# A change to a kernel

A Trainium2 kernel in raw Bass. Each change is traced through the code before it is run; then its result is given, and at the end why.

## The inputs

The reference program's inputs, by name, type and shape:

~~~text
x: float32 [4, 256, 256]
itok_BxS_13_99985: int32 [4, 256]
ctx_2048: float32 [4, 256, 256]
L0_attn_Wq1: float32 [256, 128]
L0_attn_Wq2: float32 [128, 512]
L0_attn_Wk1: float32 [256, 128]
L0_attn_Wk2: float32 [128, 512]
L0_attn_Wv: float32 [256, 512]
L0_attn_Wo: float32 [512, 256]
L0_attn_norm_w: float32 [512]
L0_ffn_weight: float32 [256, 256]
L0_ffn_bias: float32 [256]
L1_attn_w_project: float32 [768, 256]
L1_attn_w_out: float32 [256, 256]
L1_xattn_ln_w: float32 [256]
L1_xattn_ln_b: float32 [256]
L1_xattn_wq: float32 [2048, 256]
L1_xattn_wq_scale: float32 []
L1_xattn_q_in_scale: float32 [256]
L1_xattn_wqx: float32 [2048, 256]
L1_xattn_wqx_scale: float32 []
L1_xattn_qx_in_scale: float32 [256]
L1_xattn_wk: float32 [1024, 256]
L1_xattn_wk_scale: float32 []
L1_xattn_k_in_scale: float32 [256]
L1_xattn_wv: float32 [1024, 256]
L1_xattn_wv_scale: float32 []
L1_xattn_v_in_scale: float32 [256]
L1_xattn_w_kv_x: float32 [2048, 256]
L1_xattn_qln_w: float32 [128]
L1_xattn_qln_b: float32 [128]
L1_xattn_kln_w: float32 [128]
L1_xattn_kln_b: float32 [128]
L1_xattn_qxln_w: float32 [128]
L1_xattn_qxln_b: float32 [128]
L1_xattn_kxln_w: float32 [128]
L1_xattn_kxln_b: float32 [128]
L1_xattn_wproj: float32 [256, 4096]
L1_xattn_proj_w_scale: float32 []
L1_xattn_proj_in_scale: float32 []
L1_xattn_proj_smooth: float32 [4096]
L1_ffn_w_router: float32 [256, 128]
L1_ffn_w_gate: float32 [256, 1024]
L1_ffn_w_up: float32 [256, 1024]
L1_ffn_w_down: float32 [128, 256]
L1_ffn_amplitudes: float32 [128, 8, 2]
L1_ffn_expert_scale: float32 [128]
L1_ffn_shared_w_gate: float32 [256, 256]
L1_ffn_shared_w_up: float32 [256, 256]
L1_ffn_shared_w_down: float32 [256, 256]
~~~

## The kernel

This version passes the check below. Parts that the changes do not touch are left out, as marked.

~~~python
from contextlib import ExitStack
import numpy as np
import concourse.bass as bass
from concourse import mybir
F32 = mybir.dt.float32
F32R = mybir.dt.float32r
BF16 = mybir.dt.bfloat16
I32 = mybir.dt.int32
U16 = mybir.dt.uint16
U32 = mybir.dt.uint32
ALU = mybir.AluOpType
ACT = mybir.ActivationFunctionType
AX = mybir.AxisListType
P = 128
B, S, D = 4, 256, 256
KD = D // P
HALF = 2 * S
HT = HALF // P
# ... lines 19 to 22 left out
G, HPG, HD = 8, 2, 128
# ... lines 24 to 33 left out
class Order:
    def __init__(self, eng, sem, base=0):
        self.eng, self.sem, self.base, self.n = eng, sem, base, 0
# ... lines 37 to 39 left out
    def wait(self):
        self.eng.wait_ge(self.sem, self.base + self.n)
# ... lines 42 to 61 left out
KINDS = ("q", "qx", "k", "v")
# ... lines 63 to 67 left out
class Fills:
# ... lines 69 to 72 left out
    def plan(self, bank, name):
        self.place[name] = (bank, self.had[bank])
        self.had[bank] += 1
    def claim(self, pe, name):
        bank, before = self.place[name]
# ... lines 78 to 84 left out
    def wait_full(self, eng, name):
        bank, before = self.place[name]
        eng.wait_ge(self.full[bank], before + 1)
        return bank
    def drain(self, ins, name):
        ins.then_inc(self.drained[self.place[name][0]], 1)
    def wait_drained(self, eng, name):
        bank, before = self.place[name]
        eng.wait_ge(self.drained[bank], before + 1)
# ... lines 94 to 96 left out
STEPS = 2 * NG
LN_STAGES = ("R", "H", "T", "C", "Q1", "Q2", "M")
C_SPLIT = {3: "x", 4: "q", 5: "k", 6: "v"}
# ... lines 100 to 130 stand in the diff
            f.plan(FILL_BANKS[j], ("slot", o.n, j))
# ... lines 132 to 150 stand in the diff
        fill(OUT, OUT + 1)
    if o.scores:
        fill(*range(SCORES, SCORES + 4))
W_COLS = {0: (0, 256), 1: (256, 256), 2: (512, 128), 3: (640, 128)}
CENTRED = (0, 1, 2, 4)
def plan_mixed(f):
    at = 0
    def take(*names):
        nonlocal at
        for name in names:
            f.plan(at % 4, name)
# ... lines 162 to 190 left out
def plan_front(f):
    ring, at = list(range(8)), 0
# ... lines 193 to 219 left out
    ring, at = list(range(4)), 0
# ... lines 221 to 234 left out
    ring, at = list(range(4)), 0
    take(*[("S", 0, n) for n in range(HG)])
    turns = 0
    def turn(*names):
        nonlocal turns
        for name in names:
            f.plan(4 + turns % 2, name)
            turns += 1
    for i in range(STEPS + 1):
# ... lines 244 to 249 left out
        for h in range(2):
            if h == 1 and i == 0:
                turn(("xT", "T", 1, 0), ("xT", "T", 1, 1))
            if h == 1 and i == 1:
                turn(("Yt", 1, 0), ("Yt", 1, 1))
            if h == 1 and i in C_SPLIT:
                what = C_SPLIT[i]
                turn(*[("xT", "C", 1, k) if what == "x" else (what, 1, k) for k in range(2)])
            if h == 0 and i == OUT_STEP:
                turn(("Yc", h, 0), ("Yc", h, 1))
# ... lines 260 to 266 stand in the diff
            f.plan(6 + (i - 1) // 2 % 2, ("O", (i - 1) // 2))
    for o in SLOTS[:ITEMS + 2]:
        plan_slot(f, o)
    plan_mixed(f)
def front_stage(nc, c, a):
    with Stage(nc) as st:
        fills = Fills(st.sem, 8)
# ... lines 274 to 285 left out
        normed = [st.sem(f"normed{h}") for h in both]
# ... lines 287 to 292 left out
        scaled_kind, rounded, split_kind = st.sem("scaled_kind"), st.sem("rounded"), st.sem("split_kind")
        raw_loaded, late_loaded, hi_ready = st.sem("raw_loaded"), st.sem("late_loaded"), st.sem("hi_ready")
        raw_p_loaded = st.sem("raw_p_loaded")
        proj_read, rstd_ready, negated = st.sem("proj_read"), st.sem("rstd_ready"), st.sem("negated")
        probs_laid = st.sem("probs_laid")
# ... lines 298 to 300 left out
        base = (0, 18)
        x = [c.x_all[:, h] for h in both]
        xn, xT = c.xn, c.xT
# ... lines 304 to 307 left out
        kv = [c.work[:, b + 8:b + 10, :] for b in base]
        state = [c.work[:, b + 10:b + 12, :] for b in base]
        gate = [c.work[:, b + 12:b + 16, :] for b in base]
        square = [[c.work[:, n, :] for n in (b + 16, b + 17, 40, 41)] for b in base]
        hT = [c.work[:, b + 2:b + 6, :] for b in base]
        opening = [c.work[:, b + 6:b + 8, :] for b in base]
        gate2 = [c.work[:, b + 8:b + 10, :] for b in base]
        qT = [c.work[:, b:b + 4, :] for b in base]
        kT = [c.work[:, b + 4:b + 6, :] for b in base]
        v_tok = [c.work[:, b + 6:b + 10, :].rearrange("p (e a) (b n) -> p e (a b) n", e=2, b=2) for b in base]
# ... lines 318 to 325 stand in the diff
        tern = c.work[:, 37:39, :].rearrange("p s (r i) -> p s r i", r=2)
        wq = [a[f"L1_xattn_{n}"].rearrange("(g r p) i -> g p r i", r=HPG, p=P) for n in ("wq", "wqx")]
        wkv = [a[f"L1_xattn_{n}"].rearrange("(g p) i -> g p i", p=P) for n in ("wk", "wv")]
        wkvx = a["L1_xattn_w_kv_x"].rearrange("(s g p) i -> s g p i", s=2, p=P)
        wproj = a["L1_xattn_wproj"].rearrange("(o p) (s g n) -> o g p s n", p=P, s=2, g=G)
        LOADS, P_LOADS = 6, 2
# ... lines 332 to 366 left out
        with nc.Block() as block:
            @block.sync
            def _(sp):
                def whole(w):
                    return a[w].rearrange("(k p) n -> p k n", p=P)
                sp.dma_start(x[0], c.x_in[0]).then_inc(x_loaded[0], 16)
                sp.dma_start(c.tok_rows[:], c.tok_in).then_inc(token_loaded, 16)
                sp.dma_start(c.w_q1, whole("L0_attn_Wq1")).then_inc(w1_loaded, 16)
                sp.dma_start(c.w_k1, whole("L0_attn_Wk1")).then_inc(w1_loaded, 16)
                sp.dma_start(raw[:, 0:4], a["ctx_2048"].rearrange("e (r p) i -> p e r i", p=P)).then_inc(ctx_loaded, 16)
                sp.dma_start(c.w_q2, a["L0_attn_Wq2"]).then_inc(w2_loaded, 16)
                sp.dma_start(c.w_k2, a["L0_attn_Wk2"]).then_inc(w2_loaded, 16)
                sp.dma_start(c.w_v, whole("L0_attn_Wv")).then_inc(w2_loaded, 16)
                sp.dma_start(x[1], c.x_in[1]).then_inc(x_loaded[1], 16)
                sp.dma_start(raw_tern, a["L0_ffn_weight"].rearrange("(r p) i -> p r i", p=P)).then_inc(tern_loaded, 16)
                sp.dma_start(raw[:, 5:8], a["L1_attn_w_project"].rearrange("(s r p) i -> p s r i", s=3, p=P)).then_inc(
                    proj_loaded, 16)
                sp.dma_start(raw[:, 8], a["L1_attn_w_out"].rearrange("(r p) i -> p r i", p=P)).then_inc(out_loaded, 16)
                sp.dma_start(c.w_o, whole("L0_attn_Wo")).then_inc(wo_loaded, 16)
                norm = a["L0_attn_norm_w"].rearrange("(f p o) -> f p o", p=P, o=1)
                for f in range(NF):
                    sp.dma_start(c.norm_col[:, f:f + 1], norm[f]).then_inc(wo_loaded, 16)
                sp.dma_start(c.bias[:], a["L0_ffn_bias"].partition_broadcast(P)).then_inc(bias_loaded, 16)
                for tile, src in small:
                    sp.dma_start(tile if tile.shape[-1] == 1 else tile[:], src).then_inc(small_loaded, 16)
                sp.wait_ge(small_loaded, 16 * len(small))
                def load_heads(g):
                    for n in range(2):
                        sp.dma_start(c.raw_w[:, 2 * n:2 * n + 2, :], wq[n][g]).then_inc(raw_loaded, 16)
                    for n in range(2):
                        sp.dma_start(c.raw_w[:, 4 + n, :], wkv[n][g]).then_inc(raw_loaded, 16)
                        sp.dma_start(c.raw_w[:, 6 + n, :], wkvx[n][g]).then_inc(raw_loaded, 16)
                def load_out(g):
                    for n in range(2):
                        sp.dma_start(c.raw_p[:, n], wproj[n][g]).then_inc(raw_p_loaded, 16)
                def move_item_probs(o):
                    item = o.n - 2
                    if item >= 2:
                        fills.wait_full(sp, ("slot", o.n - 1, OUT + 1))
                    sp.wait_ge(probs_laid, 2 * item + 2)
                    for i in range(BLOCKS):
                        for j in range(BLOCKS):
                            sp.dma_start(c.probsT[item % 2][32 * j:32 * j + 32, :, i, :],
                                         c.probs_laid[32 * i:32 * i + 32, :, j, :]).then_inc(probs_moved[item % 2], 16)
                fills.wait_full(sp, ("gate", 0, 0))
# ... lines 412 to 426 stand in the diff
                            sp.dma_start(tile, src).then_inc(late_loaded, 16)
                    if o.turns:
                        move_item_probs(o)
                for moved in probs_moved:
                    sp.wait_ge(moved, (ITEMS // 2) * (16 * MOVES))
                sp.wait_ge(raw_p_loaded, 16 * P_LOADS * G)
                sp.wait_ge(raw_loaded, 16 * LOADS * G)
                sp.wait_ge(late_loaded, 16 * len(late))
                for h in range(2):
                    sp.wait_ge(result, HT * h + HT)
                    sp.dma_start(c.out[h], x[h]).then_inc(stored, 16)
                sp.wait_ge(stored, 32)
            @block.tensor
            def _(pe):
                def turn_tokens(stage, h, tokens, count):
                    pe.wait_ge(normed[h], count)
# ... lines 443 to 448 left out
                def turned(stage, h):
                    for k in range(KD):
                        fills.wait_drained(pe, ("xT", stage, h, k))
# ... lines 452 to 602 left out
                def average(i):
# ... lines 604 to 612 left out
                    for t in range(2):
                        for total in range(2):
                            for n in range(HG):
                                cols = slice(j * P + 32 * n, j * P + 32 * n + 32)
                                weights = c.ones32[:, e, :] if total else v_tok[h][:, e, 2 * s + t, cols]
# ... lines 618 to 625 left out
                def heads_out(h):
                    fills.wait_drained(pe, ("O", 4 * h + 3))
                    project("Yc", h, oT[h], c.w_outT)
                def turn_weight(name, w):
                    bank = fills.claim(pe, name)
                    if w < 6:
                        rows = ([0, 1], [2, 3], [4], [5], [6], [7])[w]
                        blocks = [c.raw_w[:, r, k * P:(k + 1) * P] for k in range(KD) for r in rows]
                    else:
                        blocks = [c.raw_p[:, o, w - 6, h * P:(h + 1) * P] for h in range(HPG) for o in range(2)]
                    for i, block_ in enumerate(blocks):
                        turned_ = c.ps[:, bank, i * P:(i + 1) * P]
                        if w in CENTRED:
                            last = pe.matmul(turned_, block_, c.centre[:], start=True, stop=True)
                        else:
                            last = pe.transpose(turned_, block_, c.ident[:])
                    fills.filled(last, name)
# ... lines 643 to 676 stand in the diff
                    product(bank, 0, 0)
                    product(bank, 256, 2)
                    fills.filled(product(bank, 384, 3), name)
# ... lines 680 to 697 left out
                def average_item(o):
                    item = o.n - 3
                    pe.wait_ge(proj_read, 4 * item + 4)
                    pe.wait_ge(probs_moved[item % 2], (item // 2 + 1) * (16 * MOVES))
                    for side in range(2):
                        name = ("slot", o.n, OUT + side)
                        bank = fills.claim(pe, name)
# ... lines 705 to 711 stand in the diff
                    for j in range(HEADS_T, HEADS_T + 3):
                        fills.wait_drained(pe, ("slot", o.n, j))
                    for i in range(4):
                        side, h = divmod(i, 2)
                        name = ("slot", o.n, SCORES + i)
                        bank = fills.claim(pe, name)
                        for t in range(2):
                            last = pe.matmul(c.ps[:, bank, t * S:(t + 1) * S], c.qT[:, side, h, t * P:(t + 1) * P],
                                             c.kT[:, side, :], start=True, stop=True)
# ... lines 721 to 729 stand in the diff
                    for t in range(2):
                        for i in range(4):
                            for m, w in enumerate((c.wp_hi[par], c.wp_lo[par])):
                                last = pe.matmul(c.ps[:, bank, t * D:(t + 1) * D], c.cat[:, i, t * P:(t + 1) * P],
                                                 w[:, i, :], start=i == 0 and m == 0, stop=i == 3 and m == 1)
                    fills.filled(last, name)
# ... lines 736 to 752 stand in the diff
                    if o.scores:
                        score_item(o)
                def mix_route(h):
# ... lines 756 to 899 left out
            def _(act):
                def take_tokens(stage, h):
                    for k in range(KD):
                        name = ("xT", stage, h, k)
                        bank = fills.wait_full(act, name)
                        fills.drain(act.activation(xT[h][:, k, :], c.ps[:, bank, :], ACT.Copy), name)
                def take_square(name, dst):
                    bank = fills.wait_full(act, name)
                    fills.drain(act.activation(dst.rearrange("p k n -> p (k n)"), c.ps[:, bank, :], ACT.Copy), name)
                def take_hidden(h):
                    for n in (0, 1):
                        name = ("hid", h, n)
                        bank = fills.wait_full(act, name)
                        fills.drain(act.activation(hid[h][:, n, :], c.ps[:, bank, :], ACT.Copy), name)
# ... lines 914 to 956 left out
                def exps(i, pair):
# ... lines 958 to 960 left out
                    for n in (2 * pair, 2 * pair + 1):
                        bank = fills.bank(("S", i, n))
                        for t in range(2):
                            at = 4 * pair + 2 * t + n % 2
# ... lines 965 to 973 left out
                def take_probs(i):
# ... lines 975 to 977 left out
                    fills.drain(act.activation(pT[i % 2][:, 0, :], c.ps[:, bank, :], ACT.Copy), name)
                def take_affine(h):
                    for k in range(KD):
# ... lines 981 to 983 left out
                        fills.drain(act.activation(xT[h][:, k, :], c.ps[:, bank, :], ACT.Identity,
                                                   scale=c.vec[:, w:w + 1], bias=c.vec[:, b:b + 1]), name)
                    for k in range(KD):
                        fills.wait_drained(act, ("xT", "Q", h, k))
                def scale_kind(h, n):
                    m = len(KINDS) * h + n
                    if n >= 2:
                        act.wait_ge(split_kind, m - 1)
                    for k in range(KD):
                        col = VEC[KINDS[KIND_ORDER[n]]] + k
                        act.activation(y16[h][:, n % 2, k * HALF:(k + 1) * HALF], xT[h][:, k, :], ACT.Copy,
                                       scale=c.vec_inv[:, col:col + 1]).then_inc(scaled_kind, 1)
                def take_weight(name, w, par):
                    bank = fills.wait_full(act, name)
                    if w < 4:
                        col, width = W_COLS[w]
                        for k in range(KD):
                            last = act.activation(c.w_hi[par][:, k, col:col + width], c.ps[:, bank, k * width:(k + 1) * width],
                                                  ACT.Copy, scale=c.w_scale[:, w, k:k + 1])
                        last.then_inc(hi_ready, 1)
                    elif w < 6:
                        ins = act.activation(c.w_x[par][:, :, (w - 4) * P:(w - 3) * P],
                                             c.ps[:, bank, 0:2 * P].rearrange("p (k n) -> p k n", k=KD), ACT.Copy)
                        fills.drain(ins, name)
                    else:
                        act.activation(c.wp_hi[par][:, HPG * (w - 6):HPG * (w - 5), :],
# ... lines 1010 to 1025 stand in the diff
                        bank = fills.wait_full(act, name)
                        at = 2 * (what == "qxln")
                        fills.drain(act.activation(dst.rearrange("p h n -> p (h n)"), c.ps[:, bank, :], ACT.Identity,
                                                   scale=c.query_affine[:, at:at + 1], bias=c.query_affine[:, at + 1:at + 2]), name)
                        if j == HEADS_T:
                            name = ("slot", o.n, j + 1)
                            bank = fills.wait_full(act, name)
                            for side, what in enumerate(("kln", "kxln")):
                                w, b = VEC[what + "_w"], VEC[what + "_b"]
                                last = act.activation(c.kT[:, side, :], c.ps[:, bank, side * S:(side + 1) * S], ACT.Identity,
# ... lines 1036 to 1050 left out
                def softmax_item(o, side):
                    act.wait_ge(negated, 4 * o.n + (2 * side - 2))
                    if o.turns:
                        act.wait_ge(probs_laid, 2 * o.n - 3 + side)
# ... lines 1055 to 1062 left out
                def visit(o):
                    if o.n == 0:
                        take_projection(o, 0)
                        next_weights(o)
                        take_projection(o, 1)
                        return
                    if o.weights:
                        next_weights(o)
                    if o.projects:
                        take_projection(o, 0)
# ... lines 1073 to 1082 stand in the diff
                        softmax_item(o, 0)
                        softmax_item(o, 1)
                def mix_tokens(h):
                    for k in range(KD):
                        name = ("xT", "M", h, k)
                        bank = fills.wait_full(act, name)
                        fills.drain(act.activation(m_xT[h][:, k, :], c.ps[:, bank, :], ACT.Copy), name)
                def mix_route(h):
                    name = ("route", h)
                    bank = fills.wait_full(act, name)
                    fills.drain(act.activation(logits[h].rearrange("p t n -> p (t n)"), c.ps[:, bank, :], ACT.Copy), name)
# ... lines 1094 to 1111 left out
                def mix_copy(name, dst):
                    bank = fills.wait_full(act, name)
                    fills.drain(act.activation(dst, c.ps[:, bank, :], ACT.Copy), name)
                for at, src, rows in vecs:
                    act.dma_start(c.vec_rows[at:at + rows, :], src.rearrange("(r p) -> r p", p=P)).then_inc(vec_loaded, 16)
# ... lines 1117 to 1150 left out
                for i in range(STEPS + 1):
# ... lines 1152 to 1157 left out
                    what = C_SPLIT.get(i)
                    if what == "x":
                        take_tokens("C", 1)
                    if what == "q":
                        take_queries(1)
# ... lines 1163 to 1169 stand in the diff
                        scale_kind(0, QUANTISED[i + 1])
                for o in SLOTS[:ITEMS + 2]:
                    visit(o)
# ... lines 1173 to 1176 left out
                take_item_average(SLOTS[ITEMS + 2])
# ... lines 1178 to 1192 left out
            def _(v):
                order = Order(v, dve_order)
                def take_moments(stage, h, src):
                    for t in range(HT):
                        order.mark(v.bn_stats(c.half_stats[:, h, t, :], src[:, t, :]))
                    order.wait()
                    for t in range(HT):
                        v.bn_aggr(c.half_mv[:, h, t, :], c.half_stats[:, h, t, :]).then_inc(moments, 1)
                def normalise(stage, h, src, out, done):
                    v.wait_ge(root, roots.index((stage, h)) + 1)
                    for t in range(HT):
                        ins = v.tensor_scalar(out[:, t, :], src[:, t, :], c.half_mv[:, h, t, 0:1], c.half_rstd[:, h, t:t + 1],
                                              ALU.subtract, ALU.mult)
                        if done is None:
                            order.mark(ins)
                        else:
                            ins.then_inc(done, 1)
                    if done is None:
                        order.wait()
                def layernorm(stage, h, src, out, done):
                    take_moments(stage, h, src)
                    normalise(stage, h, src, out, done)
                def layernorm_x(stage, h):
                    layernorm(stage, h, x[h], xn[h], normed[h])
                def add(kind, h, scale=None):
                    for t in range(HT):
                        name = (kind, h, t // 2)
                        bank = fills.wait_full(v, name)
                        y = c.ps[:, bank, t % 2 * D:t % 2 * D + D]
                        if scale is None:
                            ins = v.tensor_tensor(x[h][:, t, :], x[h][:, t, :], y, ALU.add)
                        else:
                            ins = v.scalar_tensor_tensor(out=x[h][:, t, :], in0=y, scalar=scale[:, t:t + 1], in1=x[h][:, t, :],
                                                         op0=ALU.mult, op1=ALU.add)
                        if t % 2:
                            fills.drain(ins, name)
                    fills.wait_drained(v, (kind, h, 1))
                    fills.wait_drained(v, (kind, h, 0))
                def ternary_weight():
# ... lines 1232 to 1242 left out
                    v.tensor_tensor(above, above, w, ALU.add).then_inc(ternary_ready, 1)
# ... lines 1244 to 1333 left out
                def row_max(i, pair):
                    first = fills.wait_full(v, ("S", i, 2 * pair))
                    fills.wait_full(v, ("S", i, 2 * pair + 1))
                    for t in range(2):
                        at = 4 * pair + 2 * t
# ... lines 1339 to 1355 left out
                def quantise(h, n):
                    m = len(KINDS) * h + n
                    y, e = y16[h][:, n % 2, :], e16[h][:, n % 2, :]
                    v.wait_ge(scaled_kind, KD * m + KD)
                    order.link(v.tensor_scalar(y, y, FP8_MAX, -FP8_MAX, ALU.min, ALU.max))
                    if n >= 2:
                        v.wait_ge(split_kind, m - 1)
                    order.link(v.tensor_scalar(e.bitcast(U16), y.bitcast(U16), 0x7F80, None, ALU.bitwise_and))
                    order.link(v.tensor_scalar(e, e, 2.0 ** -6, 24.0, ALU.max, ALU.mult))
                    v.tensor_tensor(y, y, e, ALU.add).then_inc(rounded, 1)
                def take_weight(name, w, g):
# ... lines 1367 to 1373 stand in the diff
                            cols = (slice(None), k, slice(col, col + width))
                            last = v.scalar_tensor_tensor(out=c.w_lo[par][cols], in0=c.ps[:, bank, k * width:(k + 1) * width],
                                                          scalar=c.w_scale[:, w, k:k + 1], in1=c.w_hi[par][cols],
                                                          op0=ALU.mult, op1=ALU.subtract)
                    else:
                        rows = (slice(None), slice(HPG * (w - 6), HPG * (w - 5)), slice(None))
                        last = v.scalar_tensor_tensor(out=c.wp_lo[par][rows], in0=c.ps[:, bank, :].rearrange("p (h n) -> p h n", h=HPG),
# ... lines 1381 to 1389 stand in the diff
                        for i in range(2):
                            name = ("proj", o.n, 2 * t + i)
                            rstd = c.head_rstd[:, t, 3 * i:3 * i + 3].unsqueeze(2).broadcast_to([P, 3, HD])
                            fills.drain(v.tensor_tensor(c.heads[:, o.par, t, 3 * i:3 * i + 3, :],
                                                        c.ps[:, fills.bank(name), 0:3 * HD].rearrange("p (h n) -> p h n", n=HD),
                                                        rstd, ALU.mult), name)
                def quantise_item(o):
                    for side in range(2):
                        fills.wait_drained(v, ("slot", o.n - 1, OUT + side))
                    order.link(v.tensor_scalar(c.cat_y, c.cat_y, FP8_MAX, -FP8_MAX, ALU.min, ALU.max))
                    round_steps(v, order, c.cat_y, c.cat_e, c.cat.rearrange("p i n -> p (i n)")).then_inc(cat_ready, 1)
                def item_max(o, side):
                    for h in range(HPG):
                        bank = fills.wait_full(v, ("slot", o.n, SCORES + 2 * side + h))
# ... lines 1404 to 1406 left out
                def invert_sums(o, side):
                    fills.wait_drained(v, ("slot", o.n - 1, SCORES + 2 * side + 1))
                    order.mark(v.reciprocal(c.score_inv[:, 4 * side:4 * side + 4], c.score_sum[:, 4 * side:4 * side + 4]))
                def lay_item_probs(o, side):
# ... lines 1411 to 1418 left out
                    laid = c.probs_laid.rearrange("p k j (s i b) -> p s i (k j) b", s=2, i=4)[:, side]
                    v.transpose(laid, c.probs[:, side].rearrange("p h t (k b) -> p (h t) k b", b=32)).then_inc(probs_laid, 1)
                def add_item(o):
# ... lines 1422 to 1425 left out
                    fills.drain(v.tensor_tensor(total, total, c.ps[:, bank, :], ALU.add), name)
                def visit(o):
                    if o.turns:
                        invert_sums(o, 0)
                    if o.outputs:
                        quantise_item(o)
                    if o.turns:
                        lay_item_probs(o, 0)
                        invert_sums(o, 1)
                    if o.weights:
                        next_weights(o)
                    if o.turns:
# ... lines 1438 to 1448 stand in the diff
                def mix_best(h):
                    fills.wait_drained(v, ("route", h))
# ... lines 1451 to 1458 left out
                def mix_coef(h):
# ... lines 1460 to 1476 left out
                    v.tensor_tensor(coef[h], pick[h][:, 0], pick[h][:, 2], ALU.add).then_inc(coef_ready, 1)
# ... lines 1478 to 1507 left out
                def mix_result(h):
                    for t in range(HT):
                        bank = fills.wait_full(v, ("Ym", h, t // 2))
                        v.tensor_tensor(x[h][:, t, :], x[h][:, t, :], c.ps[:, bank, t % 2 * D:t % 2 * D + D],
                                        ALU.add).then_inc(result, 1)
# ... lines 1513 to 1564 left out
                for i in range(STEPS + 1):
# ... lines 1566 to 1584 left out
                    if i == OUT_STEP + 1:
                        normalise("Q1", 0, x[0], xn[0], None)
                        take_moments("Q2", 0, xn[0])
                    if i == 1:
                        ternary_tail(1)
                        take_moments("C", 1, x[1])
# ... lines 1591 to 1603 stand in the diff
                invert_sums(late_turn, 0)
                quantise_item(late_turn)
                lay_item_probs(late_turn, 0)
                add_item(late_turn)
                fills.wait_drained(v, ("slot", ITEMS + 1, ADD))
                take_moments("M", 0, x[0])
                invert_sums(late_turn, 1)
                lay_item_probs(late_turn, 1)
                normalise("M", 0, x[0], m_xn[0], normed[0])
# ... lines 1613 to 1624 left out
                fills.wait_drained(v, ("slot", ITEMS + 3, ADD))
# ... lines 1626 to 1643 left out
            def _(pool):
# ... lines 1645 to 1652 left out
                def constants():
# ... lines 1654 to 1660 left out
                    order.link(pool.affine_select(out=c.causal[:], in_=c.causal[:], compare_op=ALU.is_ge,
                                                  fill=-1.0e9, base=0, pattern=[[-1, P]], channel_multiplier=1))
# ... lines 1663 to 1679 left out
                def add_bias(h):
                    pool.wait_ge(bias_loaded, 16)
                    pool.wait_ge(normed[h], normed_count("T"))
                    pool.tensor_tensor(x[h], x[h], c.bias[:].unsqueeze(1).broadcast_to([P, HT, D]), ALU.add).then_inc(biased, 1)
# ... lines 1684 to 1686 left out
                def head_scale(o, t):
                    pool.wait_ge(proj_read, 4 * o.n + 2 * t + 2)
# ... lines 1689 to 1691 left out
                def visit(o):
                    if o.projects:
                        head_scale(o, 0)
                        head_scale(o, 1)
                def split(h, n):
                    m = len(KINDS) * h + n
                    pool.wait_ge(rounded, m + 1)
                    y, e = y16[h][:, n % 2, :], e16[h][:, n % 2, :]
                    pool.tensor_tensor(c.xq[:, KIND_ORDER[n], :, h, :], y.rearrange("p (k n) -> p k n", k=KD),
                                       e.rearrange("p (k n) -> p k n", k=KD), ALU.subtract).then_inc(split_kind, 1)
# ... lines 1702 to 1716 left out
                zero_values(1)
                root_of("C", 1)
                root_of("Q1", 0)
# ... lines 1720 to 1732 stand in the diff
def build(nc, a, out):
    c, kept = Core(), ExitStack()
    with kept:
        held = kept
        def sb(name, *shape, dt=F32):
            return held.enter_context(nc.sbuf_tensor(name, list(shape), dt))
        c.ps = kept.enter_context(nc.psum_tensor("ps", [P, 8, 512], F32))
# ... lines 1740 to 1799 left out
        c.exp_sum = sb("exp_sum", P, HT)
        c.route = sb("route", P, 3, HT)
        c.coef_nb = sb("coef_nb", P, HT, NB)
# ... lines 1803 to 1814 stand in the diff
        group = overlay("group", [
            ("w_hi0", F32R, KD, 768), ("w_lo0", F32R, KD, 768), ("w_x0", F32, KD, 2 * P),
            ("wp_hi0", F32R, 4, D), ("wp_lo0", F32R, 4, D),
            ("wp_hi1", F32R, 4, D), ("wp_lo1", F32R, 4, D),
            ("squares", F32, 2, 6, HD), ("w_hi1", F32R, KD, 768), ("heads", F32, 2, 2, 6, HD),
            ("raw_w", F32, 8, D), ("raw_p", F32, 2, 2, HPG * HD), ("probsT0", F32, 2, BLOCKS, 2 * P), ("cat", F32R, 4, S),
            ("values", F32, B, 2, 2, HD), ("qT", F32, 2, HPG, S), ("kT", F32, 2, S), ("w_lo1", F32R, KD, 768),
            ("w_x1", F32, KD, 2 * P), ("cat_y", BF16, 4 * S), ("probs", F32, 2, HPG, 2, S), ("cat_e", BF16, 4 * S),
            ("probsT1", F32, 2, BLOCKS, 2 * P)])
# ... lines 1824 to 1827 left out
        c.values, c.qT, c.kT, c.cat_y, c.probs, c.cat_e = (
            group[n] for n in ("values", "qT", "kT", "cat_y", "probs", "cat_e"))
# ... lines 1830 to 1868 left out
~~~

## The check

Each version is built for the chip and then run in the instruction-level simulator with its race detector on. The run must end, and the outputs must be finite and agree with the reference within bounds. A version can fail by a data race, a semaphore race, a deadlock, NaN or inf, wrong values, a read of memory that it has not written, or a refusal by the build. The simulator fills memory that was never written with NaN and refuses most reads of bytes that still belong to an earlier tile.

## Change 1, to the kernel above

~~~diff
--- before.py
+++ after.py
@@ -100,31 +100,46 @@
 OUT_STEP, QUANT_STEP = 10, 12
 QUANTISED = {13: 0, 14: 1, 15: 2, 16: 3}
 SQUARE = ("q", "k", "v", "out")
-WEIGHTS, ADD, HEADS_T, OUT, SCORES = 0, 2, 3, 6, 8
-FILL_BANKS = (5, 6, 4, 7, 5, 6, 7, 4, 5, 6, 7, 4)
+ADD, HEADS_T, OUT, SCORES = 0, 1, 4, 6
+FILL_BANKS = (4, 7, 5, 6, 7, 4, 5, 6, 7, 4)
+W_BANKS = (5, 6, 7)
 W_FILLS = 6
 ITEMS = G * B
 FIRST_STEPS = {8: (0, 1), 9: (2, 3), 11: (4, 5)}
 BLOCKS = P // 32
 MOVES = BLOCKS * BLOCKS
 KIND_ORDER = (0, 2, 3, 1)
+ITEM_ORDER = [(0, 0), (0, 1), (1, 0), (1, 1), (0, 2), (0, 3), (1, 2), (1, 3)]
+ITEM_ORDER += [(g, s) for g in range(2, G) for s in range(B)]
+FIRST_SLOT = {g: ITEM_ORDER.index((g, 0)) for g in range(G)}
+HEAD_SLOTS = {1: (0, 0, 0, 1, 1, 1), 2: (6, 6, 6, 7, 7, 7), 3: (9, 9, 11, 11, 8, 8)}
+HEAD_SLOTS.update({g: tuple(B * (g - 1) + 1 + w // 2 for w in range(6)) for g in range(4, G)})
+OUT_SLOTS = {0: 2, 1: 3, 2: 10}
+OUT_SLOTS.update({g: B * g for g in range(3, G)})
+W_PLAN = {}
+for g in range(1, G):
+    for w in range(6):
+        W_PLAN.setdefault(HEAD_SLOTS[g][w], []).append((g, w))
+for g in range(G):
+    W_PLAN.setdefault(OUT_SLOTS[g], []).extend([(g, 6), (g, 7)])
+HI_ORDER = [(0, w) for w in range(4)] + [at for n in sorted(W_PLAN) for at in W_PLAN[n] if at[1] not in (4, 5)]
 class Slot:
     def __init__(self, n):
-        self.n, self.g, self.s = n, n // B, n % B
+        self.n = n
         self.projects = n < ITEMS
-        self.weights = n < ITEMS and (self.s == 0 or n < ITEMS - B)
+        self.weights = W_PLAN.get(n, ())
         self.scores = 1 <= n <= ITEMS
         self.turns = 2 <= n <= ITEMS + 1
         self.averages = 3 <= n <= ITEMS + 2
         self.outputs = 4 <= n
-        self.group_of_average, self.seq_of_average = divmod(n - 3, B)
-        self.group_of_output, self.seq_of_output = divmod(n - 4, B)
+        if self.projects:
+            self.g, self.s = ITEM_ORDER[n]
+        if self.averages:
+            self.group_of_average = ITEM_ORDER[n - 3][0]
+        if self.outputs:
+            self.group_of_output, self.seq_of_output = ITEM_ORDER[n - 4]
         self.par = n % 2
 SLOTS = [Slot(n) for n in range(ITEMS + 4)]
-def slot_weights(o):
-    if o.s == 0:
-        return o.g, (6, 7)
-    return o.g + 1, (2 * o.s - 2, 2 * o.s - 1)
 def plan_slot(f, o):
     def fill(*fills_of):
         for j in fills_of:
@@ -132,19 +147,19 @@
     if o.projects:
         f.plan(0, ("proj", o.n, 0))
         f.plan(1, ("proj", o.n, 1))
-    if o.n == 0:
-        f.plan(4, ("Yc", 1, 0))
-        f.plan(5, ("Yc", 1, 1))
-    if o.weights:
-        fill(WEIGHTS, WEIGHTS + 1)
+    for i, (g, w) in enumerate(o.weights):
+        f.plan(W_BANKS[i], ("W", g, w))
     if o.projects:
         f.plan(2, ("proj", o.n, 2))
         f.plan(3, ("proj", o.n, 3))
     if o.outputs:
         fill(ADD)
+    if o.n == 0:
+        f.plan(4, ("Yc", 1, 0))
+        f.plan(5, ("Yc", 1, 1))
     if o.scores:
         fill(*range(HEADS_T, HEADS_T + 3))
-    if o.n == 1:
+    if o.n == 2:
         f.plan(4, ("xT", "Q", 1, 0))
         f.plan(7, ("xT", "Q", 1, 1))
     if o.averages:
@@ -260,7 +275,7 @@
             if h == 0 and i == QUANT_STEP:
                 turn(("xT", "Q", 0, 0), ("xT", "Q", 0, 1))
             if h == 0 and i in FIRST_STEPS:
-                turn(*[("first", w) for w in FIRST_STEPS[i]])
+                turn(*[("W", 0, w) for w in FIRST_STEPS[i]])
         if i < STEPS:
             turn(("P", i, 1), ("P", i, 2))
         if 0 <= i - 1 < STEPS and i % 2:
@@ -318,8 +333,8 @@
         oT = [c.work[:, b + 10:b + 12, :] for b in base]
         probs = [c.work[:, s:s + 3, :].rearrange("p a n -> p (a n)").rearrange("p (h n) -> p h n", h=HG) for s in (36, 39)]
         pT = [c.work[:, s:s + 3, :] for s in (30, 33)]
-        y16 = [c.work[:, b:b + 2, :].bitcast(BF16) for b in base]
-        e16 = [c.work[:, b + 2:b + 4, :].bitcast(BF16) for b in base]
+        y16 = [w[:, 0:2, :].bitcast(BF16) for w in (c.work[:, 0:4, :], c.quant)]
+        e16 = [w[:, 2:4, :].bitcast(BF16) for w in (c.work[:, 0:4, :], c.quant)]
         twice = [c.work[:, b + 4:b + 6, :].rearrange("p a (b n) -> p (a b) n", b=2) for b in base]
         raw = c.work[:, 18:27, :].rearrange("p s (r i) -> p s r i", r=2)
         raw_tern = c.work[:, 36, :].rearrange("p (r i) -> p r i", r=2)
@@ -412,15 +427,17 @@
                 load_heads(0)
                 load_out(0)
                 for w in range(W_FILLS):
-                    fills.wait_full(sp, ("first", w))
+                    fills.wait_full(sp, ("W", 0, w))
                 load_heads(1)
                 for o in SLOTS:
-                    if o.weights:
-                        fills.wait_full(sp, ("slot", o.n, WEIGHTS + 1))
-                    if o.s == 0 and o.g + 1 < G:
-                        load_out(o.g + 1)
-                    if o.s == B - 1 and o.g + 2 < G:
-                        load_heads(o.g + 2)
+                    for g, w in o.weights:
+                        fills.wait_full(sp, ("W", g, w))
+                    for g in range(1, G - 1):
+                        if o.n == max(HEAD_SLOTS[g]):
+                            load_heads(g + 1)
+                    for g in range(G - 1):
+                        if o.n == OUT_SLOTS[g]:
+                            load_out(g + 1)
                     if o.n == (G - 1) * B:
                         fills.wait_full(sp, ("proj", o.n, 3))
                         for tile, src in late:
@@ -643,34 +660,30 @@
                 def first_weights(w):
                     if w == 0:
                         pe.wait_ge(raw_loaded, 16 * LOADS)
-                    turn_weight(("first", w), w)
+                    turn_weight(("W", 0, w), w)
                 def next_weights(o):
-                    if o.s == 0:
-                        pe.wait_ge(raw_p_loaded, (o.g + 1) * (16 * P_LOADS))
-                    if o.s == 1:
-                        pe.wait_ge(raw_loaded, (o.g + 2) * (16 * LOADS))
-                    g, ws = slot_weights(o)
-                    for i, w in enumerate(ws):
-                        turn_weight(("slot", o.n, WEIGHTS + i), w)
+                    for g, w in o.weights:
+                        if w == 6:
+                            pe.wait_ge(raw_p_loaded, (g + 1) * (16 * P_LOADS))
+                        if w < 6 and o.n == min(HEAD_SLOTS[g]):
+                            pe.wait_ge(raw_loaded, (g + 1) * (16 * LOADS))
+                        turn_weight(("W", g, w), w)
                 def weights_ready(g):
                     for w in range(W_FILLS):
-                        if g == 0:
-                            fills.wait_drained(pe, ("first", w))
-                        else:
-                            fills.wait_drained(pe, ("slot", (g - 1) * B + 1 + w // 2, WEIGHTS + w % 2))
+                        fills.wait_drained(pe, ("W", g, w))
                 def project_item(o, t):
                     b, par = o.s, o.g % 2
                     def product(bank, at, kind):
                         col, width = W_COLS[kind]
-                        if t == 0 and o.n in (0, 2):
-                            pe.wait_ge(split_kind, 2 * o.n + KIND_ORDER.index(kind) + 1)
+                        if t == 0 and o.n in (0, 4):
+                            pe.wait_ge(split_kind, o.n + KIND_ORDER.index(kind) + 1)
                         for k in range(KD):
                             x_ = c.xq[:, kind, k, b // 2, b % 2 * S + t * P:b % 2 * S + (t + 1) * P]
                             for m, w in enumerate((c.w_hi[par], c.w_lo[par])):
                                 last = pe.matmul(c.ps[:, bank, at:at + width], x_, w[:, k, col:col + width],
                                                  start=k == 0 and m == 0, stop=k == KD - 1 and m == 1)
                         return last
-                    if t == 0 and o.s == 0:
+                    if t == 0 and o.n == FIRST_SLOT[o.g]:
                         weights_ready(o.g)
                     name = ("proj", o.n, 2 * t)
                     bank = fills.claim(pe, name)
@@ -705,7 +718,7 @@
                         cols = slice(side * P, (side + 1) * P)
                         for kt in range(2):
                             last = pe.matmul(c.ps[:, bank, :].rearrange("p (i n) -> p i n", i=BLOCKS),
-                                             c.values[:, o.seq_of_average, kt, side, :],
+                                             c.values[:, item % 4, kt, side, :],
                                              c.probsT[item % 2][:, kt, :, cols], start=kt == 0, stop=kt == 1)
                         fills.filled(last, name)
                 def score_item(o):
@@ -721,9 +734,9 @@
                         fills.filled(last, name)
                 def output_item(o):
                     pe.wait_ge(cat_ready, o.n - 3)
-                    if o.seq_of_output == 0:
-                        for i in range(2):
-                            fills.wait_drained(pe, ("slot", o.n - 4, WEIGHTS + i))
+                    if o.n - 4 == FIRST_SLOT[o.group_of_output]:
+                        for w in (6, 7):
+                            fills.wait_drained(pe, ("W", o.group_of_output, w))
                     name = ("slot", o.n, ADD)
                     bank = fills.claim(pe, name)
                     par = o.group_of_output % 2
@@ -736,17 +749,17 @@
                 def visit(o):
                     if o.projects:
                         project_item(o, 0)
-                    if o.n == 0:
-                        heads_out(1)
                     if o.weights:
                         next_weights(o)
                     if o.projects:
                         project_item(o, 1)
                     if o.outputs:
                         output_item(o)
+                    if o.n == 0:
+                        heads_out(1)
                     if o.scores:
                         turn_item_heads(o)
-                    if o.n == 1:
+                    if o.n == 2:
                         turn_tokens("Q", 1, twice[1], normed_count("Q2"))
                     if o.averages:
                         average_item(o)
@@ -1010,16 +1023,15 @@
                                        c.ps[:, bank, :].rearrange("p (h n) -> p h n", h=HPG),
                                        ACT.Copy, scale=c.out_scale[:]).then_inc(hi_ready, 1)
                 def next_weights(o):
-                    g, ws = slot_weights(o)
-                    for i, w in enumerate(ws):
-                        take_weight(("slot", o.n, WEIGHTS + i), w, g % 2)
+                    for g, w in o.weights:
+                        take_weight(("W", g, w), w, g % 2)
                 def take_projection(o, t):
                     for i in range(2):
                         bank = fills.wait_full(act, ("proj", o.n, 2 * t + i))
                         for h in range(3):
                             act.activation(c.squares[:, t, 3 * i + h, :], c.ps[:, bank, h * HD:(h + 1) * HD], ACT.Square,
                                            accum_out=c.head_sum[:, t, 3 * i + h:3 * i + h + 1])
-                        act.activation(c.values[:, o.s, t, i, :], c.ps[:, bank, 3 * HD:4 * HD], ACT.Copy).then_inc(proj_read, 1)
+                        act.activation(c.values[:, o.n % 4, t, i, :], c.ps[:, bank, 3 * HD:4 * HD], ACT.Copy).then_inc(proj_read, 1)
                 def take_item_heads(o):
                     for j, dst, what in ((HEADS_T, c.qT[:, 0], "qln"), (HEADS_T + 2, c.qT[:, 1], "qxln")):
                         name = ("slot", o.n, j)
@@ -1073,10 +1085,13 @@
                         take_projection(o, 1)
                     if o.scores:
                         take_item_heads(o)
-                    if o.n == 1:
+                    if o.n == 2:
                         take_affine(1)
-                        for m in range(len(KINDS)):
-                            scale_kind(1, m)
+                        scale_kind(1, 0)
+                        scale_kind(1, 1)
+                    if o.n == 3:
+                        scale_kind(1, 2)
+                        scale_kind(1, 3)
                     if o.averages:
                         take_item_average(o)
                     if o.scores:
@@ -1163,7 +1178,7 @@
                     if what == "v":
                         take_values(1)
                     for w in FIRST_STEPS.get(i, ()):
-                        take_weight(("first", w), w, 0)
+                        take_weight(("W", 0, w), w, 0)
                     if i == QUANT_STEP:
                         take_affine(0)
                     if i + 1 in QUANTISED:
@@ -1367,7 +1382,7 @@
                     if w in (4, 5):
                         return
                     bank, par = fills.bank(name), g % 2
-                    v.wait_ge(hi_ready, 6 * g + (w if w < 4 else w - 2) + 1)
+                    v.wait_ge(hi_ready, HI_ORDER.index((g, w)) + 1)
                     if w < 4:
                         col, width = W_COLS[w]
                         for k in range(KD):
@@ -1381,9 +1396,8 @@
                                                       scalar=c.out_scale[:], in1=c.wp_hi[par][rows], op0=ALU.mult, op1=ALU.subtract)
                     fills.drain(last, name)
                 def next_weights(o):
-                    g, ws = slot_weights(o)
-                    for i, w in enumerate(ws):
-                        take_weight(("slot", o.n, WEIGHTS + i), w, g)
+                    for g, w in o.weights:
+                        take_weight(("W", g, w), w, g)
                 def normalise_item(o):
                     for t in range(2):
                         v.wait_ge(rstd_ready, 2 * o.n + t + 1)
@@ -1438,11 +1452,19 @@
                         lay_item_probs(o, 1)
                     if o.outputs:
                         add_item(o)
+                    if o.n == 1:
+                        normalise("Q1", 1, x[1], xn[1], None)
+                        take_moments("Q2", 1, xn[1])
                     if o.projects:
                         normalise_item(o)
+                    if o.n == 0:
+                        add("Yc", 1)
+                        take_moments("Q1", 1, x[1])
                     if o.n == 1:
-                        for m in range(len(KINDS)):
-                            quantise(1, m)
+                        normalise("Q2", 1, xn[1], twice[1], normed[1])
+                    if o.n in (2, 3):
+                        quantise(1, 2 * o.n - 4)
+                        quantise(1, 2 * o.n - 3)
                     if o.scores:
                         item_max(o, 0)
                         item_max(o, 1)
@@ -1591,13 +1613,10 @@
                     if i == 2:
                         normalise("C", 1, x[1], xn[1], normed[1])
                     for w in FIRST_STEPS.get(i, ()):
-                        take_weight(("first", w), w, 0)
+                        take_weight(("W", 0, w), w, 0)
                     if i in QUANTISED:
                         quantise(0, QUANTISED[i])
                 take_heads(STEPS - 1)
-                add("Yc", 1)
-                layernorm("Q1", 1, x[1], xn[1], None)
-                layernorm("Q2", 1, xn[1], twice[1], normed[1])
                 for o in SLOTS[:ITEMS + 1]:
                     visit(o)
                 late_turn, older, last_item = SLOTS[ITEMS + 1:]
@@ -1720,13 +1739,15 @@
                 root_of("Q2", 0)
                 for n in range(len(KINDS)):
                     split(0, n)
+                visit(SLOTS[0])
                 root_of("Q1", 1)
                 root_of("Q2", 1)
-                for o in SLOTS[0:2]:
+                visit(SLOTS[1])
+                for o in SLOTS[2:4]:
                     visit(o)
-                for n in range(len(KINDS)):
-                    split(1, n)
-                for o in SLOTS[2:ITEMS]:
+                    split(1, 2 * o.n - 4)
+                    split(1, 2 * o.n - 3)
+                for o in SLOTS[4:ITEMS]:
                     visit(o)
                 root_of("M", 0)
                 root_of("M", 1)
@@ -1803,12 +1824,15 @@
         c.second = sb("second", P, 2048)
         c.xn_second = c.second[:, 0:HT * D].rearrange("p (t d) -> p t d", t=HT)
         c.xT_second = c.second[:, HT * D:].rearrange("p (k n) -> p k n", k=KD)
-        c.probs_laid = c.second[:].rearrange("p (k j n) -> p k j n", k=2, j=BLOCKS)
+        c.laid = sb("laid", P, 2048)
+        c.probs_laid = c.laid[:].rearrange("p (k j n) -> p k j n", k=2, j=BLOCKS)
         front = overlay("front", [
             ("w_q1", F32, KD, HID), ("w_k1", F32, KD, HID), ("w_q2", F32, E2), ("w_k2", F32, E2),
             ("w_v", F32, KD, E2), ("w_o", F32, E2 // P, D),
             ("w_ternaryT", F32, KD, D), ("w_q1T", F32, KD, D), ("w_k1T", F32, KD, D), ("w_v1T", F32, KD, D),
-            ("xn", F32, HT, D), ("xT", F32, KD, HALF), ("work", F32, 42, 512)])
+            ("xn", F32, HT, D), ("xT", F32, KD, HALF), ("work", F32, 42, 512),
+            ("under_laid", F32, 3, 512), ("quant", F32, 4, 512)])
+        c.quant = front["quant"]
         c.w_q1, c.w_k1, c.w_q2, c.w_k2, c.w_v, c.w_o = (front[n] for n in ("w_q1", "w_k1", "w_q2", "w_k2", "w_v", "w_o"))
         c.w_ternaryT, c.w_q1T, c.w_k1T, c.w_v1T = (front[n] for n in ("w_ternaryT", "w_q1T", "w_k1T", "w_v1T"))
         c.xn, c.xT, c.work = [front["xn"], c.xn_second], [front["xT"], c.xT_second], front["work"]
~~~

### Trace

1. Hunks in order.
   - Constants: `WEIGHTS` goes; slot fills are renumbered over `FILL_BANKS`; `W_BANKS`, `ITEM_ORDER`, `HEAD_SLOTS`, `OUT_SLOTS`, `W_PLAN` and `HI_ORDER` arrive.
   - `Slot`: `weights` becomes a list; g and s come from `ITEM_ORDER`.
   - `plan_slot`: weight fills use banks 5, 6, 7; Yc moves after ADD; xT Q moves to slot 2.
   - "first" becomes ("W", 0, w).
   - `y16[1]`, `e16[1]` move to `c.quant`.
   - SP: `load_heads` and `load_out` triggers.
   - PE: weight waits, `split_kind` at slots 0 and 4, `values` by `item % 4`, output waits, visit order.
   - ACT: weights, `values` index, `scale_kind` spread over slots 2 and 3.
   - DVE: `HI_ORDER` wait; half 1's Yc add, Q1 and Q2 move into visits, and quantise moves from slot 1 to slots 2 and 3.
   - Pool: roots and splits interleaved with visits.
   - Build: `laid` (8 KiB), `under_laid` (6 KiB), `quant` (8 KiB).

2. Tables. `ITEM_ORDER` gives slots 0,1 = group 0; 2,3 = group 1; 4,5 = group 0; 6,7 = group 1; 8 onward as before. `FIRST_SLOT` is 0, 2, 8, 12, 16, 20, 24, 28. Heads of group 1 come at slots 0 and 1, group 2 at 6 and 7, group 3 at 8, 9, 11, group 4 at 13 to 15, group 7 at 25 to 27. No slot holds more than three weights, so `W_BANKS[i]` stays in range. Each group's heads precede its first slot. `ITEM_ORDER[n - 4]` reaches index 31 at n = 35, in range.

3. Are weights overwritten while read? Group 2 writes parity 0 at slot 6; group 0 last projects at slot 5. Group 3 starts at slot 8, after group 1's slot 7. Group 4 starts at 13, after 11. ACT first passes `fills.wait_full`, for a fill issued after those matmuls, and DVE writes the `lo` half behind ACT's `hi_ready`; the Trainium skill's TensorE page has MATMULs complete in program order. Output weights: group 2 at slot 10, after group 0's outputs at 4, 5, 8, 9; group 3 at 12, after group 1's 6, 7, 10, 11; group 4 at 16, after group 2's last at 15. No overlap.

4. Raw loads. `load_heads(2)` issues at slot 1 (max of group 1), (3) at 7, (4) at 11. PE waits `(g + 1) * 96` at the minimum slot: 192 at slot 0, 288 at 6, 384 at 8. SP has issued each before. `load_out(1)` goes out at slot 2, (2) at 3, (3) at 10; PE waits 64 at slot 3, 96 at 10. SP issues `load_out(1)` in slot 2, so slot 3's W wait is not ahead of its own load.

5. Does `hi_ready` match ACT's order? Entries 0 to 3 are group 0, then slot 0 gives (1,0..2) as 5 to 7, slot 1 gives (1,3) as 8, slot 2 gives (0,6),(0,7) as 9, 10. ACT walks the same `o.weights`; weights 4 and 5 do not increment and are excluded. Counts agree.

6. Bank order. Slot 0, bank 5: W(1,0), then Yc(1,1); PE runs `next_weights`, project 1, `heads_out(1)`, matching. Slot 2, bank 7: HEADS_T, xT Q(1,1), SCORES+2; bank 4: xT Q(1,0), SCORES+3. PE turns heads, then tokens, then scores. Slot 6: W on 5, 6, 7, ADD on 4, heads on 7, 5, 6, then averages on 7, 4 and scores on 5, 6, 7, 4: also PE's order. Slot 5's scores on 7 are drained by ACT in slot 5, which needs nothing from PE slot 6.

7. Can the moved half-1 chain deadlock? DVE slot 0: weights, normalise item 0, add Yc, moments Q1. Pool: `visit(SLOTS[0])` precedes `root_of("Q1", 1)`, so `rstd_ready` for item 0 needs no later DVE work. DVE slot 1: normalise Q1, moments Q2, normalise item 1, normalise Q2. Pool does both roots, then visit 1; Q2's moments precede DVE's wait for item 1. PE's token turn at slot 2 needs normed from DVE slot 1. The chain has no cycle.

8. Quantise chain. ACT slot 2 scales m = 4, 5; DVE slot 2 quantises them after `normalise_item`; Pool visits 2, then splits 4, 5. At slot 3, m = 6 waits `split_kind` >= 5, raised by Pool before its visit 3. `quantise(1, 2 * o.n - 4)` gives 0, 1 then 2, 3. PE slot 4 waits 4 + index + 1. All have producers earlier on their queues.

9. Half-1 lifetimes. `probs_laid` used to be all of `c.second`, which holds `xn[1]` and `xT[1]`; DVE lays probabilities from slot 2 while ACT reads `xT[1]` through slot 3. `c.laid` separates them. The old half-1 y16/e16 at work 18:22 would meet `probsT0`, moved from slot 2; `quant` replaces them. It is placed last in front. With HID = 128 and E2 = 512 inferred from the slices, and a sequential layout, work spans 30–114 KiB, `under_laid` ends at 120, `probsT1` also ends at 120 and `quant` is 120–128, clear of every group tile. ACT writes y there and DVE writes e before their reads.

10. Earlier writes in that layout. `w_hi1` is 36–42 KiB, over half 0's e16 slot 3 (36–38). ACT writes it at slot 0 after `take_projection(o, 0)`, whose second fill needed split 4, the last reader. `w_lo1` and `w_x1` (92–100) lie on pT, read by PE before slot 0's fills. `oT[1]` (86–90) lies under `qT`, first written at slot 1 after later PE fills; `heads_out(1)` is in slot 0. `twice[1]` (74–78) lies under `cat`, first written at slot 4 behind slot 3's drains; PE reads it at slot 2. `wp_hi1`/`wp_lo1` at slot 3 lie on half 0's `xn`/`xT`, finished before slot 0.

11. `values[:, n % 4]`: slot n averages item n-3; that index is rewritten at slot n+1, after a projection fill issued behind `average_item(n)`. Index 1 at slot 5 follows the average of item 1 at slot 4. Closed.

12. DVE hazards. `half_mv` for half 1 is rewritten by Q2 after `normalise` with `done=None` ends in `order.wait()`. `take_moments("Q1", 1, ...)` follows the two drained waits ending `add`. Outputs change `x[1]` only from slot 8.

13. Space. `laid` adds 8 KiB and the front overlay grows by 14 KiB; the SBUF total cannot be formed because many tensors are left out. The `overlay` body and `add_item`'s sequence index are left out too.

14. Weighing. No printed line leads to a failure. The riskiest new access is the early `w_hi1` write at slot 0 over half 0's e16; it closes on `take_projection(o, 0)` preceding `next_weights(o)` in ACT's visit. The remaining doubt is space and the hidden lines. The forecast is a pass.

Verdict before the run: it passes the check (chance of passing: 80 in 100).

### Result

The version passed the check. It also gave the right result on a Trainium2 chip.

## Why change 1 passed

A near version deadlocked:

~~~text
DeadlockException: Deadlock detected!
simulate(): machine quiescent with 57 timeline(s) still parked — deadlock:
  core 0 I-102: parked on SemWait { wait: SyncWait { sync_type: semaphore, id: 133, ant_name: Some("full5"), wait_mode: sem_ge_imm, wait_value: Some(46), wait_reg: None }, receive_overhead_ns: 0 }
  core 0 I-11197: parked on SemWait { wait: SyncWait { sync_type: semaphore, id: 188, ant_name: Some("proj_read"), wait_mode: sem_ge_imm, wait_value: Some(4), wait_reg: None }, receive_overhead_ns: 35 }
[cut]
~~~

From that version to this one:

~~~diff
--- before.py
+++ after.py
@@ -148,7 +148,4 @@
         f.plan(0, ("proj", o.n, 0))
         f.plan(1, ("proj", o.n, 1))
-    if o.n == 0:
-        f.plan(4, ("Yc", 1, 0))
-        f.plan(5, ("Yc", 1, 1))
     for i, (g, w) in enumerate(o.weights):
         f.plan(W_BANKS[i], ("W", g, w))
~~~

The place most easily broken is the fill order on banks 4 and 5 in slot 0. `plan` stores `(bank, self.had[bank])` and adds one to `had`. `wait_full` then waits for `before + 1`, so every planned fill must be issued exactly once, in plan order. This rule comes from the code.

PE's visit runs `next_weights(o)`, then `output_item`, then `heads_out(1)`. The plan agrees: `f.plan(W_BANKS[i], ("W", g, w))` comes first, and ("Yc", 1, 0) and ("Yc", 1, 1) follow ADD, once.

The near version kept the old Yc block as well. The second call overwrote `place`, but both calls advanced `had`. Bank 5 therefore held an ordinal that PE never fills, placed ahead of W(1,0).

The message fits. One timeline parks on `full5` for 46, likely the wait for W(1,0), whose target had moved one too high; whether PE's `claim` also parked is not printed. ACT takes half of item 0's projection, two `proj_read` increments, and stops in `next_weights` before `take_projection(o, 1)`. The wait for `proj_read` 4, likely Pool's `head_scale(o, 1)`, then cannot be met.

The trace in hindsight. The forecast was right. Step 6 decided it: it set the plan for bank 5, W(1,0) then Yc(1,1), against PE's visit order, and the near version's extra plan call broke that match by shifting the ordinals. Step 14 ranked the `w_hi1` write as riskiest, though the near run points to step 6's accounting.

Steps 9 and 10 rest on an inferred HID, E2 and sequential overlay. Step 10 also rests on the left-out lines that put kind 1 in the second projection fill. Step 13 left the space total and `add_item`'s index open. The pass settles that the build had space, that the overlaps raised no race, and that values agree. The run on a Trainium2 chip gave the right result as well.

To carry over. When a change moves a fill in a plan that hands out per-bank ordinals, check that each name is planned once and that the plan order on every bank equals the issuing engine's order. A leftover second plan call advances the count without any fill to meet it.
